# A change to a kernel

A Trainium2 kernel in raw Bass. Each change is traced through the code before it is run; then its result is given, and at the end why.

## The inputs

From the reference program:

~~~python
kernel_name = 'mk_flamingo_gated_d1_seqx_r4_356c52'
~~~

The reference program's inputs, by name, type and shape:

~~~text
x: float32 [32, 128, 512]
ctx_2048: float32 [32, 128, 512]
g_xattn: float32 [1]
g_ffn: float32 [1]
L0_xattn_q_w: float32 [512, 512]
L0_xattn_q_b: float32 [512]
L0_xattn_k_w: float32 [512, 512]
L0_xattn_k_b: float32 [512]
L0_xattn_v_w: float32 [512, 512]
L0_xattn_v_b: float32 [512]
L0_xattn_k_img_w: float32 [512, 512]
L0_xattn_k_img_b: float32 [512]
L0_xattn_v_img_w: float32 [512, 512]
L0_xattn_v_img_b: float32 [512]
L0_xattn_o_w: float32 [512, 512]
L0_xattn_o_b: float32 [512]
L0_xattn_norm_q_w: float32 [512]
L0_xattn_norm_k_w: float32 [512]
L0_xattn_norm_k_img_w: float32 [512]
L0_ffn_W_fc: float32 [2048, 512]
L0_ffn_W_proj: float32 [512, 2048]
~~~

## The kernel

This version passes the check below. Parts that the changes do not touch are left out, as marked.

~~~python
from contextlib import ExitStack
import concourse.bass as bass
from concourse import mybir
F32 = mybir.dt.float32
F16 = mybir.dt.float16
BF16 = mybir.dt.bfloat16
ALU = mybir.AluOpType
ACT = mybir.ActivationFunctionType
AX = mybir.AxisListType
P = 128
LN_EPS = 1e-5
QK_EPS = 1e-6
FFN_EPS = 2.0 ** -23
TINY = 1e-30
GROUP = 64
TERNARY_CLIP = 1.001171767711639404296875e-08
X_SCALE = 2.0 ** 10
# ... lines 18 to 22 left out
LOG_P_SCALE = 9.70406052783923
TOP_SCALE = 2.0 ** 15
R_MAX = 181.0
def gated_cross_attention_kernel(nc, x, ctx_t, gains, wq_t, wk_t, wv_t, wo_t, q_b, k_b, o_b, norm_q, norm_k, v_b,
                                 w_fc_t, w_proj_t, out):
    NT = x.shape[0]
    D = x.shape[2]
    C = D // P
    HID = w_fc_t.shape[2]
    M = HID // P
    HD = 32
    H = D // HD
    J = 4
    NG = NT // J
    R = 2 * P
# ... lines 38 to 49 stand in the diff
            return stack.enter_context(nc.sbuf_tensor(name, shape, dt))
        def sem(name):
            return stack.enter_context(nc.semaphore(name))
        def sems(name, n):
            return [sem(f"{name}{i}") for i in range(n)]
        banks = [stack.enter_context(nc.psum_tensor(f"bank{i}", [P, 512], F32)) for i in range(8)]
        score_ps = banks[0:4]
        q_ps, k_ps, v_ps, o_ps = score_ps
        up_ps = banks[4]
# ... lines 59 to 64 stand in the diff
        top_rows = sb("top_rows", [P, 4])
        top_is_lo = sb("top_is_lo", [P, 1])
        top_sign = sb("top_sign", [P, 1])
        top_part = sb("top_part", [P, 1])
        top_pick = sb("top_pick", [P, 4, P], F16)
        log_p = sb("log_p", [P, 1])
        ones_col = sb("ones_col", [P, 1])
        minus_half = sb("minus_half", [P, 2])
        group_mean = sb("group_mean", [P, P], BF16)
# ... lines 74 to 85 left out
        qk_norm = sb("qk_norm", [P, D])
        o_const = sb("o_const", [P, D])
        vb_col = sb("vb_col", [P, C])
        qk_top = sb("qk_top", [P, 1])
        qk_inv = sb("qk_inv", [P, 1])
        exp_scale = sb("exp_scale", [P, 1])
# ... lines 92 to 98 stand in the diff
        h_unscale = sb("h_unscale", [P, 1])
        ms_scale = sb("ms_scale", [P, 1])
        out_gain = sb("out_gain", [P, 1])
        tmp_c = sb("tmp_c", [P, 4])
        x_sb = [sb(f"x_sb{i}", [P, D]) for i in range(4)]
        ctx_sb = [sb(f"ctx_sb{i}", [P, D]) for i in range(2)]
# ... lines 105 to 137 left out
        v_hi = sb("v_hi", [P, H, HD + 1], F16)
        v_lo = sb("v_lo", [P, H, HD + 1], F16)
        m_rows = sb("m_rows", [P, P])
# ... lines 141 to 165 left out
        stage = [big[:, s * 2048:(s + 1) * 2048] for s in range(4)]
        ht_hi, ht_lo = ([big[:, o + 4096 * i:o + 4096 * i + 2048].bitcast(F16) for i in range(2)] for o in (0, 2048))
        before_out = [out_sb[i // 2][:, i % 2 * 256:(i % 2 + 1) * 256].bitcast(BF16) for i in range(4)]
        abs_w = [sb(f"abs_w{i}", [P, 512], BF16)[:, :] for i in range(TABS - 2)] + before_out[0:2]
        t_scale = [sb(f"t_scale{i}", [P, 512], BF16)[:, :] for i in range(TD - 1)] + before_out[2:3]
        t_mask = [sb(f"t_mask{i}", [P, 512], BF16)[:, :] for i in range(TD - 1)] + before_out[3:4]
        vb_wide = x1[0][:, :].rearrange("p (c k) -> p c k", c=C)
        ob_in = x1[1]
        nk_in = x1[2]
        consts_ready = sem("consts_ready")
        zeros_ready, ident_ready = sem("zeros_ready"), sem("ident_ready")
        small_in = sem("small_in")
        stage_in = sems("stage_in", 4)
        w_top_part, w_top_spread, w_top_ready, w_scale_ready, w_hi_ready = (
            sem(n) for n in ("w_top_part", "w_top_spread", "w_top_ready", "w_scale_ready", "w_hi_ready"))
        w_lo_ready = sems("w_lo_ready", 4)
# ... lines 182 to 190 stand in the diff
        ctx_in = sems("ctx_in", 2)
        out_free = sems("out_free", 2)
        dve_step = sem("dve_step")
        ln1_ready, ln1_rstd_ready, xn_ready, xt_done, xhi_ready, xlo_ready, xt_in = (
            sem(n) for n in ("ln1_ready", "ln1_rstd_ready", "xn_ready", "xt_done", "xhi_ready", "xlo_ready", "xt_in"))
        ctx_part_ready, ctx_spread, ctx_top_ready, ctx_step_ready, ctx_scale_ready, chi_ready, clo_ready = (
            sem(n) for n in ("ctx_part_ready", "ctx_spread", "ctx_top_ready", "ctx_step_ready", "ctx_scale_ready",
                             "chi_ready", "clo_ready"))
        q_done, k_done, v_done, o_done = (sem(n) for n in ("q_done", "k_done", "v_done", "o_done"))
        qraw_ready, kraw_ready, qss_ready, kss_ready = (
            sem(n) for n in ("qraw_ready", "kraw_ready", "qss_ready", "kss_ready"))
        qms_ready, qrms_ready, kms_ready, krms_ready, kw_ready, qkn_ready = (
            sem(n) for n in ("qms_ready", "qrms_ready", "kms_ready", "krms_ready", "kw_ready", "qkn_ready"))
# ... lines 204 to 209 left out
        attn_set = sem("attn_set")
        exp_ready, phi_ready, plo_ready, pv_done = (
# ... lines 212 to 214 left out
        xb_ready, x1_ready, ln2_ready, ln2_rstd_ready, x1n_ready, ft_in, fhi_ready, flo_ready = (
            sem(n) for n in ("xb_ready", "x1_ready", "ln2_ready", "ln2_rstd_ready", "x1n_ready", "ft_in", "fhi_ready",
                             "flo_ready"))
        up_done, relu_ready, hhi_ready, h_ready, hlo_ready, hh_ready, hsum_ready = (
            sem(n) for n in ("up_done", "relu_ready", "hhi_ready", "h_ready", "hlo_ready", "hh_ready", "hsum_ready"))
        hms_ready, hrms_ready, hgain_ready = (sem(n) for n in ("hms_ready", "hrms_ready", "hgain_ready"))
        hss_done = sem("hss_done")
        down_done, out_ready = (sem(n) for n in ("down_done", "out_ready"))
        block = stack.enter_context(nc.Block())
        def need(eng, s, n):
            if n > 0:
                eng.wait_ge(s, n)
        def piece(t, f):
# ... lines 228 to 242 stand in the diff
            return w2[:, n - NU, :]
# ... lines 244 to 246 left out
        def _(sp):
# ... lines 248 to 252 left out
            def load_ternary(b):
# ... lines 254 to 260 left out
                src = w_fc_t[:, b, :] if b < 4 else w_proj_t[:, (b - 4) * 4:(b - 3) * 4, :]
# ... lines 262 to 274 left out
            def transpose_k(t):
                sp.wait_ge(klo_ready, t + 1)
                need(sp, st_done, t)
                sp.dma_start_transpose(chunks(kt), flat(k_rows)).then_inc(kt_in, 16)
# ... lines 279 to 287 left out
            for s, w in enumerate((wq_t, wk_t, wv_t, wo_t)):
                sp.dma_start(stage[s], w).then_inc(stage_in[s], 16)
                if s == 1:
                    for dst, src in ((gain_in, gains), (qb_sb, q_b), (kb_sb, k_b), (qk_norm, norm_q), (nk_in, norm_k),
                                     (ob_in, o_b), (vb_col, v_b)):
                        sp.dma_start(dst[:, :], src).then_inc(small_in, 16)
                    load_tile(1, 1)
            load_ternary(0)
# ... lines 296 to 303 stand in the diff
                    transpose_x1(t - 1)
                if t == 2:
                    load_ternary(6)
                if t + 3 < NT:
# ... lines 308 to 328 left out
        def _(pe):
            def transpose4(dst, src, done):
                for c in range(C):
                    last = nc.tensor.transpose(dst[:, c * P:(c + 1) * P], src[:, c * P:(c + 1) * P], ident[:, :])
                last.then_inc(done, 1)
            def project(dst, hi, lo, w, done):
                for c in range(C):
# ... lines 336 to 338 left out
                    last = nc.tensor.matmul(dst[:, :], lo[:, col], w_hi[w][:, c, :], start=False, stop=(c == C - 1))
                last.then_inc(done, 1)
            def project_first(dst, hi, hi_ready, lo, lo_ready, w, done):
                pe.wait_ge(w_hi_ready, w + 1)
                for n, (rows, ready, weight) in enumerate(((hi, hi_ready, w_hi[w]), (lo, lo_ready, w_hi[w]),
                                                           (hi, w_lo_ready[w], w_lo[w]))):
                    pe.wait_ge(ready, 1)
                    for c in range(C):
                        last = nc.tensor.matmul(dst[:, :], rows[:, c * P:(c + 1) * P], weight[:, c, :],
# ... lines 348 to 351 left out
            def ffn_up(g, j, f, dst, banks=2):
                t, i, n = J * g + j, (j // 2 + 1) % 2, UP * (j % 2) + f
                if n == 0:
                    pe.wait_ge(ft_in, 16 * t)
                need(pe, relu_ready, piece(t, f) - banks + 1)
                for u in range(2):
                    m = 2 * n + u
                    half = slice(u * R, (u + 1) * R)
                    for c in range(C):
                        w = w1[:, c, m * P:(m + 1) * P]
                        nc.tensor.matmul(dst[:, half], w, ft[i][:, c, :], start=(c == 0), stop=False)
                        last = nc.tensor.matmul(dst[:, half], w, ft[i][:, C + c, :], start=False, stop=(c == C - 1))
                last.then_inc(up_done, 1)
            def ffn_down(t, blocks, dst):
                i = t // 2 % 2
# ... lines 367 to 374 stand in the diff
                    if m == M - 1:
                        last.then_inc(down_done, 1)
            def square_sums(t):
                pe.wait_ge(hsum_ready, 2 * UP * (t // 2 + 1))
                pe.wait_ge(relu_ready, UP * (t + 2))
                for i in range(2):
                    nc.tensor.matmul(up_ps[:, i:i + 1], hh_sum[:, i * P:(i + 1) * P], ones_col[:, :], start=True,
# ... lines 382 to 391 stand in the diff
                pe.wait_ge(qraw_ready, t + 1)
# ... lines 393 to 395 left out
                for u in range(4):
                    col = slice(u * P, (u + 1) * P)
                    for n, (q, k) in enumerate(((qt_hi, kt_hi), (qt_hi, kt_lo), (qt_lo, kt_hi))):
                        for b in range(4):
                            row = slice(b * HD, (b + 1) * HD)
                            last = nc.tensor.matmul(score_ps[b][:, col], q[row, col], k[row, col], start=(n == 0),
                                                    stop=(n == 2))
                last.then_inc(s_done, 1)
# ... lines 404 to 409 stand in the diff
            def scores_t(t):
                pe.wait_ge(mt_ready, t + 1)
                if t == 0:
                    pe.wait_ge(attn_set, 6)
                for u in range(4):
# ... lines 415 to 419 left out
                    for b in range(4):
                        row = slice(b * HD, (b + 1) * HD)
                        last = nc.tensor.matmul(score_ps[b][:, col], top_pick[row, u, :], m_sb[row, :], start=False,
                                                stop=True)
                last.then_inc(st_done, 1)
            def values(t):
                for b in range(4):
                    pe.wait_ge(plo_ready, 4 * t + b + 1)
                    for u in range(4):
# ... lines 429 to 431 left out
                        nc.tensor.matmul(dst, p_hi[b][:, q], v_hi[:, h, :], start=True, stop=False)
                        nc.tensor.matmul(dst, p_hi[b][:, q], v_lo[:, h, :], start=False, stop=False)
                        last = nc.tensor.matmul(dst, p_lo[b][:, q], v_hi[:, h, :], start=False, stop=True)
                    last.then_inc(pv_done, 1)
            def project_out(t):
# ... lines 437 to 444 stand in the diff
                pe.wait_ge(w_top_part, s + 1)
# ... lines 446 to 450 left out
            def constant_row():
# ... lines 452 to 462 stand in the diff
                more, first, up, down = not last_slot(t), t == 0, t >= 2, t >= J
                scores(t)
                if first:
# ... lines 466 to 493 stand in the diff
                    project(q_ps, xt_hi, xt_lo, 0, q_done)
                else:
                    ffn_down(NT - LAG, range(0, 4), q_ps)
# ... lines 497 to 504 stand in the diff
                    project(k_ps, ct_hi, ct_lo, 1, k_done)
                else:
                    ffn_down(NT - LAG, range(4, 8), q_ps)
# ... lines 508 to 540 stand in the diff
            pe.wait_ge(xn_ready, 1)
            transpose4(tr_a, xn, xt_done)
            spread_weight(0, up_b)
            spread_weight(1, up_b)
            project_first(q_ps, xt_hi, xhi_ready, xt_lo, xlo_ready, 0, q_done)
            spread_weight(2, up_b)
            project_first(k_ps, ct_hi, chi_ready, ct_lo, clo_ready, 1, k_done)
            constant_row()
            project_first(v_ps, ct_hi, chi_ready, ct_lo, clo_ready, 2, v_done)
            spread_weight(3, up_ps)
# ... lines 551 to 557 stand in the diff
            ffn_down(NT - 3, range(0, 8), tr_a)
            square_sums(NT - LAG)
            ffn_down(NT - 3, range(8, 16), tr_a)
            pe.wait_ge(out_ready, NT - 3)
            for j in range(2):
                for f in range(UP):
# ... lines 564 to 566 left out
            pe.wait_ge(out_ready, NT - 2)
            ffn_down(NT - 1, range(0, 16), tr_a)
        @block.scalar
        def _(act):
            def copy_hi(dst, src, done, scale=1.0):
                nc.scalar.activation(dst, src, ACT.Copy, scale=scale).then_inc(done, 1)
# ... lines 573 to 599 left out
            def v_hi_of(t):
                act.wait_ge(v_done, t + 1)
                need(act, pv_done, 4 * t)
                copy_hi(v_hi[:, :, 0:HD], v_ps[:, :].rearrange("p (h d) -> p h d", d=HD), vhi_ready, V_SCALE)
            def relu(g, j, f, src):
                k = piece(J * g + j, f)
                act.wait_ge(up_done, k + 1)
                need(act, hlo_ready, k - 2)
                need(act, hh_ready, k - 2)
                nc.scalar.activation(h_sb[k % 3][:, :], src[:, :], ACT.Relu, scale=relu_scale[:, :]).then_inc(relu_ready, 1)
# ... lines 610 to 626 left out
            def ternary(n):
                if n >= 2 * NU:
                    return
                s, loads = ternary_stage(n // 4)
                if n % 4 == 0:
# ... lines 632 to 640 stand in the diff
                copy_hi(x1_rows[:, 0, :], x1n[:, :], fhi_ready)
            def top_pairs(t):
                if t == 0:
                    act.wait_ge(attn_set, 6)
# ... lines 645 to 648 left out
            def tops(t):
                act.wait_ge(mt_done, t + 1)
                need(act, st_done, t)
                nc.scalar.activation(m_near[:, :], mt_ps, ACT.Identity, scale=top_sign[:, :]).then_inc(mnear_ready, 1)
            def exps(t, b):
                act.wait_ge(st_done, t + 1)
                nc.scalar.activation(score_ps[b][:, :], score_ps[b][:, :], ACT.Exp, scale=exp_scale[:, :],
                                     bias=log_p[:, :]).then_inc(exp_ready, 1)
            def probs_hi(t, b):
                act.wait_ge(exp_ready, 4 * t + b + 1)
                need(act, pv_done, 4 * t + b - 3)
                copy_hi(p_hi[b][:, :], score_ps[b][:, :], phi_ready)
            def weight_sum(s):
                act.wait_ge(stage_in[s], 16)
                nc.scalar.activation(w_lo[s][:, :, :].rearrange("p c n -> p (c n)"), stage[s], ACT.Abs,
                                     accum_out=w_top[:, s:s + 1]).then_inc(w_top_part, 1)
            def weight_hi(s):
# ... lines 666 to 673 stand in the diff
                more, first, up = not last_slot(t), t == 0, t >= 2
                if not first:
# ... lines 676 to 690 stand in the diff
                probs_hi(t, 1)
# ... lines 692 to 694 left out
                probs_hi(t, 3)
# ... lines 696 to 717 stand in the diff
                need(act, o_done, t)
# ... lines 719 to 738 stand in the diff
                    x_hi_first()
# ... lines 740 to 744 left out
            weight_sum(3)
# ... lines 746 to 755 stand in the diff
            for j in range(2):
                for f in range(UP):
                    relu(NG, j, f, score_ps[f])
# ... lines 759 to 761 left out
        def _(dve):
            def sub_lo(dst, src, hi, hi_ready, n, done):
                dve.wait_ge(hi_ready, n)
                nc.vector.tensor_tensor(dst, src, hi, ALU.subtract).then_inc(done, 1)
            def row_stats(src, raw, mv, pair, done, n):
                first = 4 * n + 1
# ... lines 768 to 821 left out
            def context_lo(t, par):
                dve.wait_ge(chi_ready, t + 1)
                dve.wait_ge(ctx_scale_ready, t + 1)
                need(dve, v_done, t)
                nc.vector.scalar_tensor_tensor(out=ct_lo[:, :], in0=ctx_sb[par][:, :], scalar=ctx_scale[:, :],
                                               in1=ct_hi[:, :], op0=ALU.mult, op1=ALU.subtract).then_inc(clo_ready, 1)
# ... lines 828 to 851 left out
            def ffn_out(g, j, src):
# ... lines 853 to 859 stand in the diff
            def hidden_mean_square(g, j):
                n = pairs_before(g, j)
                dve.wait_ge(hss_done, 2 * n)
# ... lines 863 to 879 stand in the diff
            def score_top(t, b):
# ... lines 881 to 883 left out
                if t == 0 and b == 0:
                    dve.wait_ge(attn_set, 7)
                nc.vector.tensor_reduce(m_rows[:, HD * b:HD * b + 4], score_ps[b][:, :].rearrange("p (u k) -> p u k", k=P),
                                        AX.X, ALU.max).then_inc(top_ready, 1)
# ... lines 888 to 914 left out
            def chain(ins):
                step[0] += 1
                ins.then_inc(dve_step, 1)
                dve.wait_ge(dve_step, step[0])
# ... lines 919 to 937 left out
            def output_constants():
                dve.wait_ge(gain_ready, 1)
                chain(nc.vector.tensor_tensor(tmp_c[:, 0:1], w_step[:, 2:3], w_step[:, 3:4], ALU.mult))
                chain(nc.vector.tensor_scalar(o_unscale0[:, :], tmp_c[:, 0:1], gain[:, 0:1], 1.0 / (V_SCALE * C_MAX), ALU.mult,
                                              ALU.mult))
# ... lines 943 to 949 stand in the diff
                x_stats(t, j % 4, g + 1 + j // J)
                context_max(t, j % 2, 2 * g + 1 + j // 2)
            def ffn_scales():
# ... lines 953 to 1013 stand in the diff
                    k_lo(t + 1)
                need(dve, o_done, t)
# ... lines 1016 to 1034 stand in the diff
            for r in range(0, P, GROUP):
                nc.vector.memset(group_mean[r:r + GROUP, r:r + GROUP], 0.5 / GROUP).then_inc(consts_ready, 1)
            for i in range(2):
                nc.vector.memset(tmp_c[:, i:i + 1], 0.0).then_inc(out_free[i], 16)
            dve.wait_ge(consts_ready, 5)
# ... lines 1040 to 1045 stand in the diff
            x_lo_first()
            weight_scale(1, up_b)
            chain(nc.vector.tensor_scalar(k_unscale0[:, :], w_step[:, 1:2], 1.0 / C_MAX, None, ALU.mult))
            context_scale(0, 0)
            chain(nc.vector.tensor_scalar(q_unscale[:, :], w_step[:, 0:1], 1.0 / X_SCALE, None, ALU.mult))
# ... lines 1051 to 1055 left out
            nc.vector.memset(tmp_c[:, 3:4], 0.0).then_inc(vb_ready, 1)
# ... lines 1057 to 1068 left out
            unit = float(HD) ** -0.5 / QK_SCALE ** 2
            chain(nc.vector.tensor_scalar(exp_scale[:, :], qk_top[:, :], unit, None, ALU.mult))
            x_stats(1, 1, 1)
# ... lines 1072 to 1095 stand in the diff
            hidden_mean_square(NG, 0)
            ffn_out(NG, 0, q_ps)
            ffn_out(NG, 1, tr_a)
            hidden_mean_square(NG, 2)
            ffn_out(NG, 2, mix_ps)
            ffn_out(NG, 3, tr_a)
        @block.gpsimd
        def _(pool):
# ... lines 1104 to 1113 left out
            def rms(t, ss, ss_ready, ms, ms_ready, scale, out_rms, done, used):
                count, before = t + 1, t
# ... lines 1116 to 1148 left out
            def hidden_sum(g, j, f):
# ... lines 1150 to 1155 left out
                if n == 2 * UP - 1:
                    pool.wait_ge(hsum_ready, 2 * UP * pairs_before(g, j) + n)
                    nc.gpsimd.tensor_tensor(hh_sum[:, 0:R], hh_sum[:, 0:R], hh_sum[:, R:2 * R], ALU.add).then_inc(hsum_ready, 1)
# ... lines 1159 to 1166 left out
                                        ALU.mult).then_inc(hgain_ready, 1)
            def ternary(n):
# ... lines 1169 to 1187 stand in the diff
                if not first:
                    x1_norm(t - 1, (t - 1) % J)
                if t > J:
# ... lines 1191 to 1205 stand in the diff
                    k_weight(t + 1)
                    k_rms_of(t + 1)
                if up:
                    hidden_sum(g, j, 0)
                if t + 2 < NT:
                    x_norm(t + 2, (t + 2) % 4)
# ... lines 1212 to 1227 stand in the diff
                                    pattern=[[-1, P]], channel_multiplier=1).then_inc(ident_ready, 1)
            pool.wait_ge(ident_ready, 1)
            nc.gpsimd.tensor_scalar(ident_b[:, :], ident[:, :], 1.0, 1.0, ALU.mult, ALU.mult).then_inc(consts_ready, 1)
# ... lines 1231 to 1280 left out
~~~

## The check

Each version is built for the chip and then run in the instruction-level simulator with its race detector on. The run must end, and the outputs must be finite and agree with the reference within bounds. A version can fail by a data race, a semaphore race, a deadlock, NaN or inf, wrong values, a read of memory that it has not written, or a refusal by the build. The simulator fills memory that was never written with NaN and refuses most reads of bytes that still belong to an earlier tile. The race detector takes semaphore waits and drains, with what follows from them, as order. Queue order serves between TensorE's matmuls and transposes, except in the row-tile case below; on another engine it does not order a compute instruction's write after an earlier compute instruction's read, whatever the distance. It also counts as data races, when nothing orders them, two engines on one PSUM bank and 32-partition quadrant, reads included; two matmuls from different row tiles of one tiling mode into one bank and quadrant; and two Pool instructions in which different Q7 cores both read or both write the same 16 partitions, the cores being counted from each operand's start partition. A wait on an engine's compute instruction covers its earlier compute instructions. Most reads of SBUF or PSUM bytes last written under another tensor's name are refused, padding included.

## Change 1, to the kernel above

~~~diff
--- before.py
+++ after.py
@@ -38,12 +38,13 @@
     UP = 4
     LAG = 4
     NU = HID * D // (P * 512)
-    TERN = 8
-    PLACES = ((0, 2, 1, 1, 1, 1, 1, 1), (0, 1, 1, 1, 1, 1, 2, 1)) + ((1,) * 8,) * 2
+    UNITS = (9, 9, 7, 7)
+    FIRST = (0, 9, 18, 25, 32)
+    RAW = FIRST[2]
     TD = 5
     TABS = 6
     TAHEAD = 4
-    assert C == 4 and M == 4 * UP and H == 16 and NT % J == 0 and J * TERN == 2 * NU
+    assert C == 4 and M == 4 * UP and H == 16 and NT % J == 0 and sum(UNITS) == 2 * NU
     stack = ExitStack()
     with stack:
         def sb(name, shape, dt=F32):
@@ -59,6 +60,7 @@
         mix_ps = banks[5]
         tr_a, up_b = banks[6:8]
         mt_ps = tr_a[:, 0:P]
+        fc_ps = mix_ps[:, 512 - 8 * NU:512]
         pv_ps = [bank[:, 0:8 * (HD + 1)].rearrange("p (b u d) -> p b u d", b=2, d=HD + 1) for bank in (mix_ps, tr_a)]
         ident = sb("ident", [P, P])
         ident_b = sb("ident_b", [P, P], BF16)
@@ -92,7 +94,6 @@
         q_unscale = sb("q_unscale", [P, 1])
         k_unscale0 = sb("k_unscale0", [P, 1])
         o_unscale0 = sb("o_unscale0", [P, 1])
-        scale_top = sb("scale_top", [P, NU])
         fc_top = sb("fc_top", [P, 1])
         fc_top_all = sb("fc_top_all", [P, 1])
         relu_scale = sb("relu_scale", [P, 1])
@@ -182,9 +183,10 @@
         w_step_ready = sem("w_step_ready")
         norms_ready = sem("norms_ready")
         gain_ready, vb_ready, wov_done, setup_dve = (sem(n) for n in ("gain_ready", "vb_ready", "wov_done", "setup_dve"))
-        abs_ready, sign_ready, gsum_done, tscale_ready, tmask_ready, tsigned_ready, tern_ready = (
-            sem(n) for n in ("abs_ready", "sign_ready", "gsum_done", "tscale_ready", "tmask_ready",
-                             "tsigned_ready", "tern_ready"))
+        abs_ready, sign_ready, gsum_done, fc_cols, raw_ready, tscale_ready, tmask_ready, tsigned_ready = (
+            sem(n) for n in ("abs_ready", "sign_ready", "gsum_done", "fc_cols", "raw_ready", "tscale_ready", "tmask_ready",
+                             "tsigned_ready"))
+        tern_pool, tern_dve = sem("tern_pool"), sem("tern_dve")
         fc_top_part, fc_top_spread, fc_top_ready, ffn_consts = (
             sem(n) for n in ("fc_top_part", "fc_top_spread", "fc_top_ready", "ffn_consts"))
         x_in = sems("x_in", 4)
@@ -228,15 +230,24 @@
             return UP * t - 2 * UP + f
         def pairs_before(g, j):
             return 2 * g + j // 2 - 1
+        def up_bank(t, f):
+            return up_b if t >= J and f % 2 == 0 else up_ps
+        def up_banks(t):
+            return 2 if t >= J else 1
         def last_slot(t):
             return t == NT - 1
-        def units(t, place, tern):
-            before = TERN * t + sum(PLACES[t][:place]) if tern else 0
-            return range(before, before + PLACES[t][place]) if tern else ()
+        def units(t, first, last):
+            if t >= J:
+                return ()
+            return [FIRST[t] + i for i in (first if t < 2 else last) if i < UNITS[t]]
         def ternary_bank(n):
-            if n < NU:
-                return up_ps
-            return o_ps if sum(PLACES[n // TERN][:6]) <= n % TERN < sum(PLACES[n // TERN][:7]) else mix_ps
+            return up_ps if n < RAW and n % 2 == 0 else up_b
+        def on_dve(n):
+            return n % 2 == 1 and n < 2 * NU - 1
+        def dve_finals(n):
+            return sum(on_dve(i) for i in range(n))
+        def pool_finals(n):
+            return n - dve_finals(n)
         def ternary_place(n):
             if n < NU:
                 return w1[:, n // 4, (n % 4) * 512:(n % 4 + 1) * 512]
@@ -296,8 +307,8 @@
             load_ternary(1)
             load_tile(2, 2)
             transpose_q(0)
+            transpose_k(0)
             load_ternary(2)
-            transpose_k(0)
             transpose_x(1)
             for t in range(NT):
                 if t > 0:
@@ -367,8 +378,9 @@
                 for m in blocks:
                     if t % 2 == 0 and m % 2 == 0:
                         pe.wait_ge(hlo_ready, UP * (t - t % 2) + m // 2 + 1)
-                    if t == 0 and m % 8 == 0:
-                        pe.wait_ge(tern_ready, NU + (NU // 2 if m == 0 else NU))
+                    if t == 0:
+                        pe.wait_ge(tern_pool, pool_finals(NU + m + 1))
+                        pe.wait_ge(tern_dve, dve_finals(NU + m + 1))
                     row = slice(m * R + t % 2 * P, m * R + t % 2 * P + P)
                     nc.tensor.matmul(dst[:, :], ht_hi[i][:, row], w2[:, m, :], start=(m == 0), stop=False)
                     last = nc.tensor.matmul(dst[:, :], ht_lo[i][:, row], w2[:, m, :], start=False, stop=(m == M - 1))
@@ -382,10 +394,16 @@
                                      stop=True).then_inc(hss_done, 1)
             def ternary(n):
                 pe.wait_ge(abs_ready, n + 1)
-                need(pe, tscale_ready, n)
-                if ternary_bank(n) is o_ps:
-                    pe.wait_ge(plo_ready, 4 * (n // TERN) + 4)
+                if n <= RAW:
+                    need(pe, raw_ready, n - 1 if n < RAW else RAW)
+                else:
+                    pe.wait_ge(tscale_ready, n)
                 nc.tensor.matmul(ternary_bank(n)[:, :], group_mean[:, :], abs_w[n % TABS], start=True, stop=True).then_inc(gsum_done, 1)
+                if n < NU:
+                    for k in range(4):
+                        last = nc.tensor.matmul(fc_ps[:, 8 * n + 2 * k:8 * n + 2 * k + 2], abs_w[n % TABS][:, k * P:(k + 1) * P],
+                                                group_mean[:, 0:P:GROUP], start=True, stop=True)
+                    last.then_inc(fc_cols, 1)
             def scores(t):
                 pe.wait_ge(qt_in, 16 * t + 16)
                 pe.wait_ge(kt_in, 16 * t + 16)
@@ -404,6 +422,8 @@
             def tops_t(t):
                 pe.wait_ge(mrows_ready, t + 1)
                 need(pe, alo_ready, t)
+                if t == 0:
+                    pe.wait_ge(setup_dve, 1)
                 if not last_slot(t):
                     pe.wait_ge(ctx_top_ready, t + 2)
                 nc.tensor.transpose(mt_ps, m_rows[:, :], ident[:, :]).then_inc(mt_done, 1)
@@ -437,8 +457,6 @@
                 if t == 0:
                     pe.wait_ge(w_lo_ready[3], 1)
                 pe.wait_ge(plo_ready, 4 * t + 4)
-                if t < J:
-                    pe.wait_ge(tscale_ready, TERN * t + sum(PLACES[t][:7]))
                 pe.wait_ge(alo_ready, t + 1)
                 project(o_ps, at_hi, at_lo, 3, o_done)
             def spread_weight(s, dst):
@@ -452,11 +470,11 @@
                 pe.wait_ge(vb_ready, 1)
                 pe.wait_ge(stage_in[3], 16)
                 for c in range(C):
-                    last = nc.tensor.matmul(mix_ps[:, :], vb_wide[:, c, :], stage[3][:, c * D:(c + 1) * D], start=(c == 0),
+                    last = nc.tensor.matmul(tr_a[:, :], vb_wide[:, c, :], stage[3][:, c * D:(c + 1) * D], start=(c == 0),
                                             stop=(c == C - 1))
                 last.then_inc(wov_done, 1)
-            def tern_units(t, place):
-                for n in units(t, place, t < J):
+            def tern_units(t, first, last):
+                for n in units(t, first, last):
                     ternary(n)
             def slot(t):
                 g, j = t // J, t % J
@@ -466,28 +484,29 @@
                     pe.wait_ge(ctx_top_ready, 2)
                 if t == 2:
                     pe.wait_ge(fc_top_part, 1)
+                    pe.wait_ge(raw_ready, RAW)
                     spread(up_ps, fc_top[:, :], fc_top_spread)
+                tern_units(t, (0, 1), (0,))
                 if down:
-                    ffn_down(t - LAG, range(4, 8), mix_ps)
-                tern_units(t, 1)
-                if down:
-                    ffn_down(t - LAG, range(8, 12), mix_ps)
-                tern_units(t, 2)
+                    ffn_down(t - LAG, range(4, 12), mix_ps)
                 tops_t(t)
+                tern_units(t, (), (1,))
                 if down:
                     ffn_down(t - LAG, range(12, 14), mix_ps)
                     if t % 2 == 0:
                         square_sums(t - LAG)
-                tern_units(t, 3)
                 scores_t(t)
                 if down:
                     ffn_down(t - LAG, range(14, 16), mix_ps)
-                tern_units(t, 4)
+                tern_units(t, (2,), ())
+                if t == 2:
+                    pe.wait_ge(tern_pool, pool_finals(NU))
+                    pe.wait_ge(tern_dve, dve_finals(NU))
+                    pe.wait_ge(fc_top_ready, 1)
+                if t == J:
+                    pe.wait_ge(tscale_ready, 2 * NU)
                 if up:
-                    if t < J:
-                        pe.wait_ge(tern_ready, NU)
-                        pe.wait_ge(fc_top_ready, 1)
-                    ffn_up(g, j, 0, up_b)
+                    ffn_up(g, j, 0, up_bank(t, 0), up_banks(t))
                 pe.wait_ge(plo_ready, 4 * t + 1)
                 if more:
                     pe.wait_ge(xt_in, 16 * t + 16)
@@ -497,8 +516,8 @@
                 if up:
                     if t % 2 == 0:
                         need(pe, hms_ready, pairs_before(g, j))
-                    ffn_up(g, j, 1, up_ps)
-                tern_units(t, 5)
+                    ffn_up(g, j, 1, up_ps, up_banks(t))
+                tern_units(t, (3,), (2,))
                 pe.wait_ge(plo_ready, 4 * t + 2)
                 if more:
                     pe.wait_ge(clo_ready, t + 2)
@@ -508,33 +527,29 @@
                 pe.wait_ge(mt_ready, t + 1)
                 if down:
                     pe.wait_ge(out_ready, t - LAG + 1)
-                elif first:
-                    pe.wait_ge(setup_dve, 1)
-                if t < J:
-                    pe.wait_ge(tscale_ready, TERN * t + sum(PLACES[t][:6]))
+                tern_units(t, (4,), (3,))
                 values(t)
                 if up:
-                    ffn_up(g, j, 2, up_b)
+                    ffn_up(g, j, 2, up_bank(t, 2), up_banks(t))
                 pe.wait_ge(attn_ready, 2 * t + 2)
                 transpose4(tr_a, attn, at_done)
+                tern_units(t, (5,), (4,))
                 if more:
                     pe.wait_ge(plo_ready, 4 * t + 3)
                     project(v_ps, ct_hi, ct_lo, 2, v_done)
                 else:
                     ffn_down(NT - LAG, range(8, 12), q_ps)
-                tern_units(t, 6)
+                tern_units(t, (6,), (5,))
                 project_out(t)
+                tern_units(t, (7,), (6,))
                 if t + 2 < NT:
                     pe.wait_ge(ctx_part_ready, t + 3)
                     spread(tr_a, ctx_part[:, :], ctx_spread, ident_b)
-                tern_units(t, 7)
+                tern_units(t, (8,), ())
                 if up:
-                    ffn_up(g, j, 3, up_ps)
+                    ffn_up(g, j, 3, up_ps, up_banks(t))
                 if more and t + 1 >= J:
-                    if t + 1 == J:
-                        pe.wait_ge(tscale_ready, 2 * NU)
                     ffn_down(t + 1 - LAG, range(0, 4), mix_ps)
-                tern_units(t + 1, 0)
             pe.wait_ge(consts_ready, 5)
             pe.wait_ge(ctx_part_ready, 1)
             spread(up_b, ctx_part[:, :], ctx_spread, ident_b)
@@ -551,7 +566,6 @@
             pe.wait_ge(w_top_ready, 4)
             pe.wait_ge(ctx_part_ready, 2)
             spread(up_ps[:, P:2 * P], ctx_part[:, :], ctx_spread, ident_b)
-            tern_units(0, 0)
             for t in range(NT):
                 slot(t)
             ffn_down(NT - LAG, range(12, 16), q_ps)
@@ -632,9 +646,15 @@
                     act.wait_ge(stage_in[s], 16 * loads)
                 src = stage[s][:, (n % 4) * 512:(n % 4 + 1) * 512]
                 need(act, gsum_done, n - TABS + 1)
+                need(act, fc_cols, min(n - TABS + 1, NU))
                 need(act, tmask_ready, n - TABS + 1)
                 nc.scalar.activation(abs_w[n % TABS], src, ACT.Abs, scale=2.0).then_inc(abs_ready, 1)
                 nc.scalar.activation(ternary_place(n), src, ACT.Sign).then_inc(sign_ready, 1)
+            def raw_scale(n):
+                act.wait_ge(gsum_done, n + 1)
+                need(act, tsigned_ready, n - TD + 1)
+                need(act, tmask_ready, n - TD + 1)
+                copy_hi(t_scale[n % TD], ternary_bank(n)[:, :], raw_ready)
             def normed_hi(t):
                 act.wait_ge(x1n_ready, t + 1)
                 need(act, ft_in, 16 * t)
@@ -666,8 +686,11 @@
                 act.wait_ge(w_scale_ready, s + 1)
                 nc.scalar.activation(w_hi[s][:, :, :].rearrange("p c n -> p (c n)"), stage[s], ACT.Identity,
                                      scale=w_scale[:, s:s + 1]).then_inc(w_hi_ready, 1)
-            def tern_units(t, place):
-                for n in units(t, place, t < J):
+            def raw_scales(t, *places):
+                for n in units(t, places, ()):
+                    raw_scale(n)
+            def tern_units(t, first, last):
+                for n in units(t, first, last):
                     ternary(n + TAHEAD)
             def slot(t):
                 g, j = t // J, t % J
@@ -676,15 +699,12 @@
                     normed_hi(t - 1)
                 if more and not first:
                     context_hi(t + 1, (t + 1) % 2)
-                tern_units(t, 0)
                 if first:
-                    weight_hi(3)
                     context_hi(1, 1)
-                tern_units(t, 1)
-                tern_units(t, 2)
+                raw_scales(t, 0, 1)
+                tern_units(t, (0,), (0,))
                 top_pairs(t)
                 tops(t)
-                tern_units(t, 3)
                 exps(t, 0)
                 probs_hi(t, 0)
                 exps(t, 1)
@@ -696,22 +716,26 @@
                 if up:
                     if t == 2:
                         act.wait_ge(ffn_consts, 1)
-                    relu(g, j, 0, up_b)
-                tern_units(t, 4)
+                    relu(g, j, 0, up_bank(t, 0))
+                raw_scales(t, 2)
                 if more:
                     square_sum(t + 1, q_raw, qraw_ready, q_ss, qss_ready)
                 if up:
                     halves(g, j, 0)
+                tern_units(t, (1,), ())
                 if more:
                     q_hi(t + 1)
                 if up:
                     relu(g, j, 1, up_ps)
-                tern_units(t, 5)
+                raw_scales(t, 3)
+                tern_units(t, (), (1,))
                 if more:
                     square_sum(t + 1, k_raw, kraw_ready, k_ss, kss_ready)
                 if up:
                     squares(g, j, 0)
                     halves(g, j, 1)
+                raw_scales(t, 4)
+                tern_units(t, (2,), ())
                 if more:
                     k_hi(t + 1)
                 act.wait_ge(at_done, t + 1)
@@ -719,20 +743,26 @@
                 copy_hi(at_hi[:, :], tr_a[:, :], ahi_ready)
                 if up:
                     squares(g, j, 1)
-                    relu(g, j, 2, up_b)
+                    relu(g, j, 2, up_bank(t, 2))
                 if more:
                     v_hi_of(t + 1)
-                tern_units(t, 6)
+                raw_scales(t, 5)
+                tern_units(t, (3, 4), (2, 3))
                 if up:
                     halves(g, j, 2)
                 if t + 2 < NT:
                     x_hi(t + 2)
+                raw_scales(t, 6)
+                tern_units(t, (5, 6), (4,))
                 if up:
                     squares(g, j, 2)
                     relu(g, j, 3, up_ps)
                     halves(g, j, 3)
                     squares(g, j, 3)
-                tern_units(t, 7)
+                raw_scales(t, 7)
+                tern_units(t, (7,), (5, 6))
+                raw_scales(t, 8)
+                tern_units(t, (8,), ())
             for s in range(3):
                 weight_hi(s)
                 if s == 0:
@@ -746,10 +776,13 @@
             q_hi(0)
             square_sum(0, k_raw, kraw_ready, k_ss, kss_ready)
             k_hi(0)
-            for n in range(TAHEAD):
+            v_hi_of(0)
+            for n in range(2):
                 ternary(n)
-            v_hi_of(0)
             x_hi(1)
+            weight_hi(3)
+            for n in range(2, TAHEAD):
+                ternary(n)
             for t in range(NT):
                 slot(t)
             normed_hi(NT - 1)
@@ -853,7 +886,8 @@
                 dve.wait_ge(down_done, J * g + j - LAG + 1)
                 dve.wait_ge(hgain_ready, pairs_before(g, j))
                 if j == 0:
-                    dve.wait_ge(tern_ready, 2 * NU)
+                    dve.wait_ge(tern_pool, pool_finals(2 * NU))
+                    dve.wait_ge(tern_dve, dve_finals(2 * NU))
                 dve.wait_ge(out_free[j % 2], 16 * (2 * g - 1 + j // 2))
                 nc.vector.scalar_tensor_tensor(out=out_sb[j % 2][:, :], in0=src[:, :], scalar=h_gain[:, j % 2:j % 2 + 1],
                                                in1=x1[j][:, :], op0=ALU.mult, op1=ALU.add).then_inc(out_ready, 1)
@@ -863,17 +897,24 @@
                 nc.vector.tensor_scalar(h_ms[:, :], up_ps[:, 0:2], ms_scale[:, :], FFN_EPS, ALU.mult,
                                         ALU.add).then_inc(hms_ready, 1)
             def ternary(n):
-                dve.wait_ge(gsum_done, n + 1)
-                need(dve, tsigned_ready, n - TD + 1)
-                if n < NU:
-                    last = nc.vector.tensor_scalar(t_scale[n % TD], ternary_bank(n)[:, :], TERNARY_CLIP, None, ALU.max,
-                                                   ALU.max, accum_out=scale_top[:, n:n + 1])
+                if n < RAW:
+                    dve.wait_ge(raw_ready, n + 1)
+                    src = t_scale[n % TD]
                 else:
-                    last = nc.vector.tensor_scalar(t_scale[n % TD], ternary_bank(n)[:, :], TERNARY_CLIP, None, ALU.max)
-                last.then_inc(tscale_ready, 1)
+                    dve.wait_ge(gsum_done, n + 1)
+                    need(dve, tsigned_ready, n - TD + 1)
+                    src = ternary_bank(n)[:, :]
+                nc.vector.tensor_scalar(t_scale[n % TD], src, TERNARY_CLIP, None, ALU.max).then_inc(tscale_ready, 1)
                 dve.wait_ge(tscale_ready, n + 1)
-                need(dve, tern_ready, n - TD + 1)
+                need(dve, tern_pool, pool_finals(n - TD + 1))
+                need(dve, tern_dve, dve_finals(n - TD + 1))
                 nc.vector.tensor_tensor(t_mask[n % TD], abs_w[n % TABS], t_scale[n % TD], ALU.is_gt).then_inc(tmask_ready, 1)
+            def ternary_final(n):
+                if n < 0 or not on_dve(n):
+                    return
+                dve.wait_ge(tmask_ready, n + 1)
+                dve.wait_ge(tsigned_ready, n + 1)
+                nc.vector.tensor_tensor(ternary_place(n), ternary_place(n), t_mask[n % TD], ALU.mult).then_inc(tern_dve, 1)
             def normed_lo(t):
                 need(dve, ft_in, 16 * t)
                 sub_lo(x1_rows[:, 1, :], x1n[:, :], x1_rows[:, 0, :], fhi_ready, t + 1, flo_ready)
@@ -943,7 +984,7 @@
                 chain(output_scale(0, ctx_top0))
             def constant_row():
                 dve.wait_ge(wov_done, 1)
-                chain(nc.vector.tensor_tensor(o_const[:, :], mix_ps[:, :], ob_in[:, :], ALU.add))
+                chain(nc.vector.tensor_tensor(o_const[:, :], tr_a[:, :], ob_in[:, :], ALU.add))
                 chain(nc.vector.tensor_scalar(o_const[:, :], o_const[:, :], gain[:, 0:1], None, ALU.mult))
                 nc.vector.memset(tmp_c[:, 2:3], 0.0).then_inc(setup_dve, 1)
             def next_stats(t, g, j):
@@ -953,61 +994,65 @@
                 dve.wait_ge(fc_top_spread, 1)
                 nc.vector.tensor_reduce(fc_top_all[:, :], up_ps[:, 0:P], AX.X, ALU.max).then_inc(fc_top_ready, 1)
                 dve.wait_ge(fc_top_ready, 1)
-                chain(nc.vector.tensor_scalar(tmp_c[:, 1:2], fc_top_all[:, :], D * X_SCALE / R_MAX, None, ALU.mult))
+                chain(nc.vector.tensor_scalar(tmp_c[:, 1:2], fc_top_all[:, :], TERNARY_CLIP, D * X_SCALE / R_MAX, ALU.max, ALU.mult))
                 chain(nc.vector.reciprocal(relu_scale[:, :], tmp_c[:, 1:2]))
-                chain(nc.vector.tensor_scalar(tmp_c[:, 1:2], fc_top_all[:, :], D / R_MAX, None, ALU.mult))
+                chain(nc.vector.tensor_scalar(tmp_c[:, 1:2], fc_top_all[:, :], TERNARY_CLIP, D / R_MAX, ALU.max, ALU.mult))
                 chain(nc.vector.tensor_tensor(h_unscale[:, :], tmp_c[:, 1:2], tmp_c[:, 1:2], ALU.mult))
                 chain(nc.vector.tensor_tensor(tmp_c[:, 0:1], h_unscale[:, :], h_unscale[:, :], ALU.mult))
                 chain(nc.vector.tensor_scalar(ms_scale[:, :], tmp_c[:, 0:1], 1.0 / HID, None, ALU.mult))
                 nc.vector.tensor_tensor(out_gain[:, :], h_unscale[:, :], gain[:, 1:2], ALU.mult).then_inc(ffn_consts, 1)
-            def tern_units(t, place):
-                for n in units(t, place, t < J):
+            def tern_units(t, first, last):
+                for n in units(t, first, last):
                     ternary(n)
+                    ternary_final(n - 2)
             def slot(t):
                 g, j = t // J, t % J
                 more, first, down, early = not last_slot(t), t == 0, t >= J, 2 <= t < J
-                tern_units(t, 0)
                 score_top(t, 0)
                 score_top(t, 1)
-                tern_units(t, 1)
                 score_top(t, 2)
                 score_top(t, 3)
                 if not first:
                     normed_lo(t - 1)
+                tern_units(t, (0,), (0,))
                 tops_t(t)
                 if first:
-                    constant_row()
                     weight_lo(3)
                 if t == 2:
                     ffn_scales()
                 if 2 < t <= J:
                     hidden_lo((t - 1) // J, (t - 1) % J, 3)
-                tern_units(t, 2)
-                if more:
+                if more and not first:
                     context_lo(t + 1, (t + 1) % 2)
                 if down and t % 2 == 0:
                     hidden_mean_square(g, j)
-                tern_units(t, 3)
+                if not first:
+                    tern_units(t, (1,), (1,))
                 probs_lo(t, 0)
+                if first:
+                    context_lo(1, 1)
                 if down:
                     ffn_out(g, j, mix_ps)
                 probs_lo(t, 1)
                 probs_lo(t, 2)
                 probs_lo(t, 3)
-                tern_units(t, 4)
                 if more:
                     q_out(t + 1)
+                if first:
+                    tern_units(t, (1,), ())
+                tern_units(t, (2,), ())
                 if t + 2 < NT:
                     next_stats(t + 2, g, j + 2)
                 if early:
                     hidden_lo(g, j, 0)
                 if more:
                     q_lo(t + 1)
-                tern_units(t, 5)
+                tern_units(t, (3,), (2,))
                 if more:
                     k_out(t + 1)
                 attention(t, 0)
                 attention(t, 1)
+                tern_units(t, (4,), (3,))
                 if early:
                     hidden_lo(g, j, 1)
                 if more:
@@ -1016,19 +1061,23 @@
                 sub_lo(at_lo[:, :], tr_a[:, :], at_hi[:, :], ahi_ready, t + 1, alo_ready)
                 if more:
                     v_lo_of(t + 1)
-                tern_units(t, 6)
+                tern_units(t, (5,), (4,))
                 if early:
                     hidden_lo(g, j, 2)
                 x1_out(t, j)
                 x1_stats(t, j)
+                tern_units(t, (6,), (5,))
                 if t + 2 < NT:
                     context_top(t + 2)
                     context_scale(t + 2, t % 2)
                     x_lo(t + 2)
-                tern_units(t, 7)
                 if t == 1:
-                    dve.wait_ge(tscale_ready, NU)
-                    nc.vector.tensor_reduce(fc_top[:, :], scale_top[:, :], AX.X, ALU.max).then_inc(fc_top_part, 1)
+                    dve.wait_ge(fc_cols, NU)
+                    nc.vector.tensor_reduce(fc_top[:, :], fc_ps, AX.X, ALU.max).then_inc(fc_top_part, 1)
+                tern_units(t, (7, 8), (6,))
+                if t == J - 1:
+                    ternary_final(2 * NU - 2)
+                    ternary_final(2 * NU - 1)
             nc.vector.memset(ones_col[:, :], 1.0).then_inc(consts_ready, 1)
             nc.vector.memset(minus_half[:, :], -0.5).then_inc(consts_ready, 1)
             chain(nc.vector.memset(group_mean[:, :], 0.0))
@@ -1040,6 +1089,19 @@
             x_stats(0, 0, 1)
             context_max(0, 0, 1)
             context_top(0, up_b)
+            lanes = ident[:, :].rearrange("p (b r u) -> p u b r", b=4, u=4)
+            chain(nc.vector.tensor_reduce(top_rows[:, :], lanes[:, :, :, 0:2], AX.XY, ALU.add))
+            chain(nc.vector.tensor_reduce(top_is_lo[:, :], ident[:, :].rearrange("p (b c) -> p b c", b=4)[:, :, 4:32], AX.XY,
+                                          ALU.add))
+            nc.vector.tensor_scalar(top_part[:, :], top_is_lo[:, :], 1.0 / TOP_SCALE, None, ALU.mult).then_inc(attn_set, 1)
+            nc.vector.tensor_scalar(top_sign[:, :], top_is_lo[:, :], 2.0 / TOP_SCALE, -1.0 / TOP_SCALE, ALU.mult,
+                                    ALU.add).then_inc(attn_set, 1)
+            nc.vector.tensor_scalar(top_pick[:, :, :], top_rows[:, :].unsqueeze(2).to_broadcast([P, 4, P]), -TOP_SCALE, None,
+                                    ALU.mult).then_inc(attn_set, 1)
+            nc.vector.memset(log_p[:, :], LOG_P_SCALE).then_inc(attn_set, 1)
+            nc.vector.memset(v_hi[:, :, HD:HD + 1], 1.0).then_inc(attn_set, 1)
+            nc.vector.memset(v_lo[:, :, HD:HD + 1], 0.0).then_inc(attn_set, 1)
+            nc.vector.memset(m_rows[:, :], 0.0).then_inc(attn_set, 1)
             weight_max(0)
             weight_scale(0, up_b)
             weight_max(1)
@@ -1072,24 +1134,12 @@
             context_max(1, 1, 1)
             weight_scale(3, up_ps)
             k_lo(0)
+            constant_row()
             v_lo_of(0)
             context_top(1, up_ps[:, P:2 * P])
             output_constants()
             context_scale(1, 1)
             x_lo(1)
-            lanes = ident[:, :].rearrange("p (b r u) -> p u b r", b=4, u=4)
-            chain(nc.vector.tensor_reduce(top_rows[:, :], lanes[:, :, :, 0:2], AX.XY, ALU.add))
-            chain(nc.vector.tensor_reduce(top_is_lo[:, :], ident[:, :].rearrange("p (b c) -> p b c", b=4)[:, :, 4:32], AX.XY,
-                                          ALU.add))
-            nc.vector.tensor_scalar(top_part[:, :], top_is_lo[:, :], 1.0 / TOP_SCALE, None, ALU.mult).then_inc(attn_set, 1)
-            nc.vector.tensor_scalar(top_sign[:, :], top_is_lo[:, :], 2.0 / TOP_SCALE, -1.0 / TOP_SCALE, ALU.mult,
-                                    ALU.add).then_inc(attn_set, 1)
-            nc.vector.tensor_scalar(top_pick[:, :, :], top_rows[:, :].unsqueeze(2).to_broadcast([P, 4, P]), -TOP_SCALE, None,
-                                    ALU.mult).then_inc(attn_set, 1)
-            nc.vector.memset(log_p[:, :], LOG_P_SCALE).then_inc(attn_set, 1)
-            nc.vector.memset(v_hi[:, :, HD:HD + 1], 1.0).then_inc(attn_set, 1)
-            nc.vector.memset(v_lo[:, :, HD:HD + 1], 0.0).then_inc(attn_set, 1)
-            nc.vector.memset(m_rows[:, :], 0.0).then_inc(attn_set, 1)
             for t in range(NT):
                 slot(t)
             normed_lo(NT - 1)
@@ -1169,19 +1219,20 @@
                 pool.wait_ge(sign_ready, n + 1)
                 pool.wait_ge(tscale_ready, n + 1)
                 nc.gpsimd.tensor_tensor(ternary_place(n), ternary_place(n), t_scale[n % TD], ALU.mult).then_inc(tsigned_ready, 1)
+                if on_dve(n):
+                    return
                 pool.wait_ge(tsigned_ready, n + 1)
                 pool.wait_ge(tmask_ready, n + 1)
-                nc.gpsimd.tensor_tensor(ternary_place(n), ternary_place(n), t_mask[n % TD], ALU.mult).then_inc(tern_ready, 1)
+                nc.gpsimd.tensor_tensor(ternary_place(n), ternary_place(n), t_mask[n % TD], ALU.mult).then_inc(tern_pool, 1)
             def x1_norm(t, j):
                 need(pool, flo_ready, t)
                 norm_rows(t, x1[j][:, :], ln2_in, ln2_ready, ln2_rstd, ln2_rstd_ready, x1n[:, :], x1n_ready)
             def rows_plus_constant(t, j):
                 need(pool, x1_ready, t)
                 nc.gpsimd.tensor_tensor(xb[:, :], x_sb[j][:, :], o_const[:, :], ALU.add).then_inc(xb_ready, 1)
-            def tern_units(t, *places):
-                for place in places:
-                    for n in units(t, place, t < J):
-                        ternary(n)
+            def tern_units(t, first, last):
+                for n in units(t, first, last):
+                    ternary(n)
             def slot(t):
                 g, j = t // J, t % J
                 more, first, up, down = not last_slot(t), t == 0, t >= 2, t >= J
@@ -1191,15 +1242,18 @@
                     hidden_lo((t - 1) // J, (t - 1) % J, 3)
                 if t > 2:
                     hidden_sum((t - 1) // J, (t - 1) % J, 3)
+                if t in (1, 2):
+                    tern_units(t - 1, (8,), ())
+                tern_units(t, (0,), ())
                 if not first:
                     rows_plus_constant(t, j)
-                tern_units(t, 0)
+                tern_units(t, (1,) if not first else (), (0, 1))
                 if down and t % 2 == 0:
                     hidden_gain(g, j)
-                tern_units(t, 1, 2, 3, 4)
                 if more:
                     q_norm(t + 1)
-                tern_units(t, 5)
+                if first:
+                    tern_units(t, (1,), ())
                 if down:
                     hidden_lo(g, j, 0)
                 if more:
@@ -1212,16 +1266,17 @@
                 if first:
                     pool.wait_ge(setup_dve, 1)
                     rows_plus_constant(0, 0)
-                tern_units(t, 6)
+                tern_units(t, (2, 3), (2,))
                 if down:
                     hidden_lo(g, j, 1)
                 if up:
                     hidden_sum(g, j, 1)
-                tern_units(t, 7)
+                tern_units(t, (4, 5), (3, 4))
                 if down:
                     hidden_lo(g, j, 2)
                 if up:
                     hidden_sum(g, j, 2)
+                tern_units(t, (6, 7), (5, 6))
             nc.gpsimd.memset(ident[:, :], 0.0).then_inc(zeros_ready, 1)
             pool.wait_ge(zeros_ready, 1)
             nc.gpsimd.affine_select(out=ident[:, :], in_=ident[:, :], compare_op=ALU.not_equal, fill=1.0, base=0,
~~~

### Trace

1. The diff in order.
   - Constants: `UNITS` (9, 9, 7, 7), `FIRST` (0, 9, 18, 25, 32), `RAW` 18. The assert gives sum 32, so NU = 16.
   - `fc_ps` is `mix_ps` columns 384 to 511; `scale_top` goes.
   - Semaphores: `tern_ready` splits into `tern_pool` and `tern_dve`; `fc_cols` and `raw_ready` are new.
   - Helpers: `up_bank`, `units`, `ternary_bank` (`up_ps`/`up_b`), `on_dve`.
   - SP: `transpose_k(0)` goes before `load_ternary(2)`.
   - PE: per-block weight waits, four extra matmuls per unit n < 16, a `setup_dve` wait in `tops_t`, `constant_row` into `tr_a`, a new slot order.
   - ACT: `raw_scale`; `weight_hi(3)` moves into setup.
   - DVE: the odd masks' final product, an in-place clip, `fc_ps` reduced into `fc_top`, `attn_set` and `constant_row` earlier.
   - Pool: odd finals skipped, new order.

2. Unit order per engine, since the counts assume it. Slot 0 uses the first tuple. PE issues 0,1 | 2 | 3 | 4 | 5 | 6 | 7 | 8. DVE issues 0 | 1 | 2 | 3 | 4 | 5 | 6 | 7,8. ACT prefetches 4 | 5 | 6 | 7,8 | 9,10 | 11 | 12 and copies raws 0,1 | 2 | ... | 8. Pool issues 0 | 1 | 2,3 | 4,5 | 6,7, and unit 8 comes in slot 1 by `tern_units(t - 1, (8,), ())`. Slot 2 uses the last tuple: PE and DVE 18..24; Pool 17, then 18,19 | 20 | 21,22 | 23,24. Slot 3 ends with 31. Every queue is ascending.

3. Banks of the group sums. Unit 0 writes `up_ps`; the setup's last reader there is `context_top(1, ...)`, and PE waits `ctx_top_ready` 2. Unit 2 rewrites `up_ps` and waits `raw_ready` 1, which is raw 0 read. Unit 17 waits 16, covering raw 15. Unit 18 waits 18. Unit 19 on `up_b` waits `tscale_ready` 19, so unit 18 was read. The spread into `up_ps` in slot 2 waits `raw_ready` 18.

4. Does `ffn_up` collide with those banks? In slots 2 and 3 it uses `up_ps` only, with banks = 1, so piece p waits for `relu_ready` p; piece 0 follows `fc_top_ready`. In slot 4, `up_b` follows `tscale_ready` 32, and piece 9 on `up_ps` waits 8 relus. `square_sums(0)` waits 8 relus as well. Clean.

5. `fc_ps` shares a bank with `pv_ps[0]` (columns 0 to 263), which DVE reads in `attention`. The bank rule concerns bank and quadrant, so disjoint columns do not help. Units at places 0 to 4 are issued before `values(t)`, when the previous attention has been waited for; places 5 to 8 come after `pe.wait_ge(attn_ready, 2 * t + 2)`. Only `ffn_up` lies between. DVE reads `fc_ps` after `fc_cols` 16, which is unit 15, place 6 of slot 1; units 16 and 17 write no `fc_ps`. The next `mix_ps` write is `values(2)`, after `fc_top_part`. A later start flag clears bits and not data, as the Trainium skill's PSUM page states, so the 128 columns keep their values.

6. Shapes: stationary [128,128], moving `group_mean[:, 0:P:GROUP]` [128,2], both bf16, output [128,2] at 8n + 2k, up to column 127 of `fc_ps`. Each value is one group's mean, so the maximum equals the former one up to rounding; the clip has moved into `ffn_scales`. All 128 columns are written before the reduction.

7. `t_scale` slots. `raw_scale(n)` waits `tsigned_ready` and `tmask_ready` n - 4, both readers of unit n - 5. For n >= 18, DVE writes directly and waits only `tsigned_ready`. Is its own earlier mask read ordered? Unit n - 4 executed `dve.wait_ge(tscale_ready, ...)` on an instruction issued after mask n - 5, and that wait covers earlier instructions. Ordered. `t_mask` waits finals through n - 5 on both engines, and DVE ran final n - 5 at unit n - 3. `abs_w` waits `gsum_done`, `fc_cols` and `tmask_ready`, all three readers.

8. Finals. Odd n < 31 go to DVE after `tmask_ready` and `tsigned_ready` n + 1; Pool does even ones and 31. Unit 31 triggers final 29, and the two closing calls return at once, so totals are reached: 15 on DVE, 17 on Pool. `ffn_down(0, ...)` waits for each block; slot 2 waits for all of w1.

9. Deadlock search. Slot 0: DVE unit 3 runs final 1, needing Pool unit 1, placed after `q_norm(1)` and before the k work that DVE needs next. Unit 5 needs Pool 2 and 3, behind `x_norm(2)` and `setup_dve`, both fed earlier. Unit 7 needs Pool 4 and 5. ACT raw 5 follows `v_hi_of(1)`, whose projection precedes PE unit 6; PE unit 7 needs raw 5. ACT 12 needs mask 6, issued before `context_top(2)`. Slot 1: DVE unit 9 needs Pool 6,7, the end of its slot 0. Slot 2: `fc_top_part` is raised before DVE units 16 and 17; Pool 18,19 needs DVE 19, placed before `probs_lo`, and precedes `q_norm(3)`. No cycle. Where SP issues loads 3 and 7 is left out; nothing printed makes ACT's slightly earlier units 12 and 28 circular.

10. `ht` overlays the stages. Under a simple batch-5-in-stage-1 layout, slot 2's pieces cover fp32 columns 0 to 1023, units 20 and 21, prefetched by the end of slot 1; 22 and 23 finish in slot 2, before pieces 4 to 7. `ternary_stage` itself is left out.

11. Moved `constant_row`. PE overwrites `tr_a` after `project_first(q_ps, ...)` waited `xlo_ready`, so the x readers are done. The next writer, `tops_t(0)`, waits `setup_dve`. It now reads `gain` before `output_constants` waits `gain_ready`. Is `gain` ordered? The writer is left out. If ACT writes it in setup, that comes before `weight_sum(3)`, for the printed lines after it contain no gain; DVE's `weight_scale(3)` and `k_lo(0)` just before depend on ACT's `weight_sum(3)` and `k_hi(0)`, which cover it. The `ob_in` wait is in omitted setup lines.

12. The earlier `attn_set` block reads `ident` after `consts_ready` 5, whose Pool increment follows `ident`; its destinations are own tensors. `weight_hi(3)` waits `w_scale_ready` 4, fed by earlier ACT work. `context_lo(1, 1)` still precedes PE's `clo_ready` wait through `probs_lo` order.

13. Forecast: a pass. The riskiest new access is the `fc_ps` write in the bank `attention` reads, closed by `attn_ready` 2t + 2; `gain` is the residual doubt.

Verdict before the run: it passes the check (chance of passing: 77 in 100).

### Result

The version passed the check. It also gave the right result on a Trainium2 chip.

## Why change 1 passed

A near version failed with a data race:

~~~text
PsumBankConflict: PSUM bank conflict (core 0): PE WRITE(bank4) and the earlier Activation READ(bank4) both use PSUM bank 4, partitions 0-31, and nothing orders them: the earlier instruction is Activation instruction #108 and engine PE is only synchronized with Activation instructions through #103.
Prior Instruction I-12216 : ACT Activation wait:S[tmask_ready]>=12 out=[dt.bfloat16@t_scale1_set:[[512, 128], [1, 512]]] in=[dt.float32@bank4_set:[[512, 128], [1, 512]], 0, 1, 0] func=ActivationFunctionType.Copy  update:S[raw_ready]++1
[cut]
~~~

From that version to this one:

~~~diff
--- before.py
+++ after.py
@@ -485,4 +485,5 @@
                 if t == 2:
                     pe.wait_ge(fc_top_part, 1)
+                    pe.wait_ge(raw_ready, RAW)
                     spread(up_ps, fc_top[:, :], fc_top_spread)
                 tern_units(t, (0, 1), (0,))
~~~

The place most easily broken is bank 4, `up_ps`, at the handover in slot 2. Even units below `RAW` = 18 put their group sums there, and ACT's `raw_scale` copies them out. PE then writes the same bank with `spread(up_ps, fc_top[:, :], fc_top_spread)`.

`fc_top_part` cannot order that copy. It follows `fc_cols` >= NU = 16, which covers units 0 to 15 only. PE's last wait inside the units is unit 17's `raw_ready` >= 16, which covers raws 0 to 15. Raw 16 is left open; `pe.wait_ge(raw_ready, RAW)` asks for 18 and closes it.

The near version lacks exactly that line. Its message names an ACT Copy reading bank4 into `t_scale1`, waiting `tmask_ready` >= 12. With n - 5 + 1 = 12, n = 16, and 16 % 5 = 1: raw 16. PE was synchronized through #103, while the copy is #108. The PE instruction's name is cut, but the printed code leaves only the spread: it is PE's first write to `up_ps` after unit 16, and unit 18, issued right after it, waits for all 18 copies before any later write there.

The deciding rule is in the message, and the Trainium skill's PSUM page agrees: two engines on one bank and quadrant must be ordered, a read by ACT included.

The near version on a chip: not run.

The trace in hindsight. Step 3 decided it: "The spread into `up_ps` in slot 2 waits `raw_ready` 18" names the line that the near version lacks. Recounted, unit 17's wait of 16 covers raw 15 and leaves raw 16 to that line. Step 13 called the `fc_ps` write the riskiest access; the run supplied shows the spread's wait as the one whose loss fails. Steps 10 (`ternary_stage`) and 11 (the writer of `gain`, the wait for `ob_in`) rested on left-out lines, step 10 on a guessed layout; the pass settles both under the check, and for the chip only that its run gave the right result.

To carry over. When a PSUM bank passes from one use to another, count which reads the next writer's waits really cover: here a signal tied to the first 16 units left the copy of unit 16 unordered, and a wait for all 18 copies closed it (17 would cover raw 16, since raw 17 reads `up_b`).
